# A change to a kernel

A Trainium2 kernel in raw Bass. Each change is traced through the code before it is run; then its result is given, and at the end why.

## The inputs

From the reference program:

~~~python
kernel_name = 'mk_recurrent_d2_jaxref_r8_03f8a8'
~~~

The reference program's inputs, by name, type and shape:

~~~text
L0_attn_x: float32 [8, 512, 128]
L0_attn_Wz: float32 [128, 128]
L0_attn_bz: float32 [128]
L0_attn_Wx: float32 [128, 128]
L0_attn_bx: float32 [128]
L0_attn_WB: float32 [128, 16]
L0_attn_bB: float32 [16]
L0_attn_WC: float32 [128, 16]
L0_attn_bC: float32 [16]
L0_attn_Wdt: float32 [128, 128]
L0_attn_bdt: float32 [128]
L0_attn_A_log: float32 [128, 16]
L0_attn_Wout: float32 [128, 128]
L0_attn_bout: float32 [128]
L0_ffn_router_w: float32 [8, 128]
L0_ffn_w1_w: float32 [8, 512, 128]
L0_ffn_w1_b: float32 [8, 512]
L0_ffn_w2_w: float32 [8, 128, 512]
L0_ffn_w2_b: float32 [8, 128]
L0_ffn_wg_w: float32 [8, 512, 128]
L0_ffn_wg_b: float32 [8, 512]
L1_attn_WQ: float32 [128, 128]
L1_attn_WK: float32 [128, 128]
L1_attn_WV: float32 [128, 128]
L1_ffn_w_ln1: float32 [128]
L1_ffn_Wq: float32 [128, 1024]
L1_ffn_Wkva: float32 [128, 48]
L1_ffn_Wkvb: float32 [16, 512]
L1_ffn_Wo: float32 [1024, 128]
L1_ffn_w_ln2: float32 [128]
L1_ffn_Wgate: float32 [128, 8]
L1_ffn_expert_bias: float32 [8]
L1_ffn_Wg: float32 [8, 128, 64]
L1_ffn_Wu: float32 [8, 128, 64]
L1_ffn_Wd: float32 [8, 64, 128]
L1_ffn_sWg: float32 [1, 128, 64]
L1_ffn_sWu: float32 [1, 128, 64]
L1_ffn_sWd: float32 [1, 64, 128]
~~~

## The kernel

This version passes the check below. Parts that the changes do not touch are left out, as marked.

~~~python
from contextlib import ExitStack
import numpy as np
import concourse.bass as bass
from concourse import mybir
ALU = mybir.AluOpType
ACT = mybir.ActivationFunctionType
AX = mybir.AxisListType.X
F32 = mybir.dt.float32
BF16 = mybir.dt.bfloat16
F32R = mybir.dt.float32r
U32 = mybir.dt.uint32
P = 128
B, L = 8, 512
J = L // P
NS = 16
E, FF = 8, 512
FT = FF // P
H, HP = 16, 8
ROPE, LAT = 32, 16
KD = ROPE + LAT + 1
I1 = 64
MT = E * I1 // P
EPS = 1e-5
MASKED = -1e30
T = B * J
NT = T * 2 + E
PASSES = 4
TP = NT // PASSES
XW = 3 * FF
XB = 2 * FF + P
WEIGHTS = [
# ... lines 32 to 36 left out
    ("before", [P, P]), ("ones", [P, P]), ("steps", [P, T]), ("tiles", [P, NT]),
# ... lines 38 to 42 left out
SETUP_ONLY = {"sel_bc", "sel_comb", "mask", "mask_t", "wq_nope_t", "wkvb_t", "wo_nope", "a_log", "bexp"}
LAYER0_ONLY = {"wexp", "before", "steps", "tiles", "router0"}
LATE = {"wexp", "cos", "sin", "wk", "wk_swap", "wq_swap", "wq1", "wk1", "wv1", "wg1", "wu1", "wd1", "ln1", "ln2", "one_row",
        "sel_den", "wlat", "router1", "bias1"}
BROADCAST = {"bout", "bias1"}
def two_layers(nc, x, w, out, xs, ys):
    with ExitStack() as ctx:
        def sb(name, shape, dt=F32):
            return ctx.enter_context(nc.sbuf_tensor(name, shape, dt))
        def sems(names, scope=ctx):
            return [scope.enter_context(nc.semaphore(n)) for n in names.split()]
        def sems_of_stage(names, scope, taken):
            first = setup_rows.num + 1 + len(taken)
            found = [scope.enter_context(nc.semaphore(n, num=first + i)) for i, n in enumerate(names.split())]
            taken += found
            return found
        c = {name: sb("c_" + name, shape) for name, shape in WEIGHTS
             if name not in SETUP_ONLY | LAYER0_ONLY}
        bank = [ctx.enter_context(nc.psum_tensor(f"bank{i}", [P, 2, L], F32)) for i in range(4)]
        def bk(i):
            return bank[i // 2][:, i % 2, :]
# ... lines 64 to 79 left out
        expert_of = only0.enter_context(nc.sbuf_tensor("expert_of", [P, NT], U32))
        bias16 = only0.enter_context(nc.sbuf_tensor("bias16", [3, E * XB], BF16))
        ones16 = only0.enter_context(nc.sbuf_tensor("ones16", [3, P], BF16))
        for name, shape in WEIGHTS:
            if name in LAYER0_ONLY:
                c[name] = only0.enter_context(nc.sbuf_tensor("c_" + name, shape, F32))
        rows_scattered, rows_gathered, late_in = sems("rows_scattered rows_gathered late_in")
        (setup_in, setup_mm, setup_act, setup_dve, setup_done, setup_bias, setup_rows) = sems(
            "setup_in setup_mm setup_act setup_dve setup_done setup_bias setup_rows")
        with ExitStack() as own:
            for name, shape in WEIGHTS:
                if name in SETUP_ONLY:
                    c[name] = own.enter_context(nc.sbuf_tensor("c_" + name, shape, F32))
            bias_part = own.enter_context(nc.sbuf_tensor("bias_part", [P, 3, E * XB // P], BF16))
            bias_rest = own.enter_context(nc.sbuf_tensor("bias_rest", [P, 2, E * XB // P], F32))
            with nc.Block() as block:
                @block.sync
                def _(sp):
                    for name, shape in WEIGHTS:
                        if name not in LATE:
                            src = w[name].partition_broadcast(P) if name in BROADCAST else w[name]
                            sp.dma_start(c[name][:, :], src).then_inc(setup_in, 16)
                    sp.wait_ge(setup_bias, 5)
                    for part in range(3):
                        sp.dma_start(bias16[part:part + 1, :], bias_part[:, part, :]).then_inc(setup_rows, 16)
                    sp.wait_ge(setup_rows, 48)
# ... lines 106 to 142 left out
                def _(act):
                    act.wait_ge(setup_in, 16 * (len(WEIGHTS) - len(LATE)))
                    nc.scalar.activation(neg_a[:], c["a_log"][:], ACT.Exp).then_inc(setup_act, 1)
                @block.tensor
                def _(pe):
                    pe.wait_ge(setup_in, 16 * (len(WEIGHTS) - len(LATE)))
                    for h in range(H):
                        nc.tensor.matmul(bk(0)[:, h * LAT:(h + 1) * LAT], c["wq_nope_t"][:, h * P:(h + 1) * P],
                                         c["wkvb_t"][:, h * LAT:(h + 1) * LAT], start=True, stop=True)
                    for h in range(H):
                        s, g = h % 4, h // 4
                        last = nc.tensor.matmul(bk(2)[32 * s:32 * s + LAT, g * P:(g + 1) * P],
                                                c["wkvb_t"][:, h * LAT:(h + 1) * LAT],
                                                c["wo_nope"][:, h * P:(h + 1) * P], start=True, stop=True)
                    last.then_inc(setup_mm, 1)
# ... lines 158 to 162 left out
        layer1(nc, sems_of_stage, bk, bank, c, x, ys, out, locals())
def chain_of(eng, sem):
    count = [0]
    def link(ins):
        count[0] += 1
        ins.then_inc(sem, 1)
        eng.wait_ge(sem, count[0])
    return link
def span(taken):
    return range(taken[0].num, taken[0].num + len(taken))
def flat(t):
    return t.rearrange("p a b -> p (a b)")
SCAN_SEMS = ("sc_copied sc_proj sc_dt_parts sc_dt_read sc_bc32 sc_bc16 sc_dt sc_u sc_tanh sc_a sc_spread sc_hc sc_added sc_yz sc_out_psum sc_done "
             "sc_act_chain sc_dve_chain")
def scan_tiles(nc, ctx):
    def sb(name, shape, dt=F32):
        return ctx.enter_context(nc.sbuf_tensor("sc_" + name, shape, dt))
    return dict(
        xn_t=sb("xn_t", [P, L]), relu_dt=sb("relu_dt", [P, L]), log_dt=sb("log_dt", [P, L]), dt=sb("dt", [P, L]),
        bc32=sb("bc32", [96, L]), r1=sb("r1", [96, L]), r2=sb("r2", [96, L]), mid=sb("mid", [96, L], BF16),
        bc16=sb("bc16", [96, L], BF16), z=sb("z", [P, L]), u=sb("u", [P, L]), a_bar=sb("a_bar", [P, 4, L]),
        ub=sb("ub", [P, L]), state=sb("state", [P, L]), hc=sb("hc", [P, 2, L]), y=sb("y", [P, L]), yz=sb("yz", [P, L]),
        rows=sb("rows", [P, J, P]))
class Scan:
    def __init__(self, nc, t, c, bk, s):
        self.nc, self.t, self.c, self.bk, self.s = nc, t, c, bk, s
        self.v = t["scan"]
    def copy_in(self, pool, batch):
        v, s = self.v, self.s
        self.nc.gpsimd.tensor_copy(v["xn_t"][:], self.t["xn_t_all"][:, bass.ds(batch * L, L)]).then_inc(s["sc_copied"], 1)
    def project(self, pe, what):
        mm, v, s, c, bk = self.nc.tensor.matmul, self.v, self.s, self.c, self.bk
        w, o, rows = {"dt": (c["wdt"], 6, P), "bc": (c["wbc"], 7, 96), "x": (c["wx"], 6, P), "z": (c["wz"], 7, P)}[what]
        if what == "dt":
            pe.wait_ge(s["sc_copied"], 1)
        elif what == "x":
            pe.wait_ge(s["sc_dt_read"], 1)
        elif what == "z":
            pe.wait_ge(s["sc_bc32"], 1)
        mm(bk(o)[0:rows, :], w[:], v["xn_t"][:], start=True, stop=True).then_inc(s["sc_proj"], 1)
    def spread(self, pe, n):
        mm, v, s, bk = self.nc.tensor.matmul, self.v, self.s, self.bk
        if n == 0:
            pe.wait_ge(s["sc_bc16"], 1)
            pe.wait_ge(s["sc_u"], 1)
            pe.wait_ge(s["sc_tanh"], 1)
        else:
            pe.wait_ge(s["sc_hc"], n)
        mm(bk(6), self.t["sel_bc"][:, n, :], v["bc16"][:], start=True, stop=True)
        mm(bk(7), self.t["sel_bc"][:, NS + n, :], v["bc16"][:], start=True, stop=True).then_inc(s["sc_spread"], 1)
    def project_out(self, pe):
        mm, v, s = self.nc.tensor.matmul, self.v, self.s
        pe.wait_ge(s["sc_yz"], 1)
        for j in range(J):
            last = mm(self.bk(6)[:, j * P:(j + 1) * P], v["yz"][:, j * P:(j + 1) * P], self.c["wout"][:], start=True, stop=True)
        last.then_inc(s["sc_out_psum"], 1)
    def take_bc(self, act):
        af, v, s = self.nc.scalar.activation, self.v, self.s
        act.wait_ge(s["sc_proj"], 2)
        af(v["bc32"][:], self.bk(7)[0:96, :], ACT.Identity, bias=self.c["bbc"][:]).then_inc(s["sc_act_chain"], 1)
        act.wait_ge(s["sc_act_chain"], 1)
        af(v["bc16"][:], v["bc32"][:], ACT.Copy).then_inc(s["sc_bc32"], 1)
    def take_dt(self, act):
        af, v, s, c = self.nc.scalar.activation, self.v, self.s, self.c
        act.wait_ge(s["sc_proj"], 2)
        af(v["log_dt"][:], self.bk(6), ACT.Abs, bias=c["bdt"][:]).then_inc(s["sc_act_chain"], 1)
        af(v["relu_dt"][:], self.bk(6), ACT.Relu, bias=c["bdt"][:]).then_inc(s["sc_dt_read"], 1)
        act.wait_ge(s["sc_act_chain"], 2)
        af(v["log_dt"][:], v["log_dt"][:], ACT.Exp, scale=-1.0).then_inc(s["sc_act_chain"], 1)
        act.wait_ge(s["sc_proj"], 3)
        af(v["z"][:], self.bk(7), ACT.Tanh, bias=self.t["half_bz"][:], scale=0.5).then_inc(s["sc_tanh"], 1)
    def logarithm(self, act):
        s, v = self.s, self.v
        act.wait_ge(s["sc_act_chain"], 3)
        self.nc.scalar.activation(v["log_dt"][:], v["log_dt"][:], ACT.Ln, bias=1.0).then_inc(s["sc_dt_parts"], 1)
    def decay(self, act, n):
        s, v = self.s, self.v
        if n == 0:
            act.wait_ge(s["sc_dt"], 1)
        if n >= 4:
            act.wait_ge(s["sc_hc"], n - 3)
        self.nc.scalar.activation(v["a_bar"][:, n % 4, :], v["dt"][:], ACT.Exp,
                                  scale=self.t["neg_a"][:, n:n + 1]).then_inc(s["sc_a"], 1)
    def add(self, eng, n):
        s, v = self.s, self.v
        eng.wait_ge(s["sc_hc"], n + 1)
        if n == 0:
            eng.tensor_copy(v["y"][:], v["hc"][:, 0, :]).then_inc(s["sc_added"], 1)
        else:
            eng.wait_ge(s["sc_added"], n)
            eng.tensor_tensor(v["y"][:], v["y"][:], v["hc"][:, n % 2, :], ALU.add).then_inc(s["sc_added"], 1)
    def split_bc(self, dve):
        ve, v, s = self.nc.vector, self.v, self.s
        self.link = link = chain_of(dve, s["sc_dve_chain"])
        dve.wait_ge(s["sc_bc32"], 1)
        link(ve.tensor_tensor(v["r1"][:], v["bc32"][:], v["bc16"][:], ALU.subtract))
        ve.tensor_copy(v["bc16"][32:64, :], v["r1"][32:64, :])
        link(ve.tensor_copy(v["mid"][:], v["r1"][:]))
        link(ve.tensor_tensor(v["r2"][:], v["r1"][:], v["mid"][:], ALU.subtract))
        ve.tensor_copy(v["bc16"][64:96, :], v["r2"][64:96, :]).then_inc(s["sc_bc16"], 1)
    def make_u(self, dve):
        ve, v, s = self.nc.vector, self.v, self.s
        dve.wait_ge(s["sc_dt_parts"], 1)
        ve.tensor_tensor(v["dt"][:], v["relu_dt"][:], v["log_dt"][:], ALU.add).then_inc(s["sc_dt"], 1)
        dve.wait_ge(s["sc_proj"], 4)
        dve.wait_ge(s["sc_dt"], 1)
        ve.scalar_tensor_tensor(v["u"][:], self.bk(6), self.c["bx"][:], v["dt"][:], ALU.add, ALU.mult).then_inc(s["sc_u"], 1)
    def step(self, dve, n):
        ve, v, s, link = self.nc.vector, self.v, self.s, self.link
        dve.wait_ge(s["sc_spread"], n + 1)
        if n == 0:
            dve.wait_ge(s["sc_u"], 1)
        link(ve.tensor_tensor(v["ub"][:], v["u"][:], self.bk(6), ALU.mult))
        dve.wait_ge(s["sc_a"], n + 1)
        if n >= 1:
            dve.wait_ge(s["sc_hc"], n)
        link(ve.tensor_tensor_scan(v["state"][:], v["a_bar"][:, n % 4, :], v["ub"][:], 0.0, ALU.mult, ALU.add))
        if n >= 2:
            dve.wait_ge(s["sc_added"], n - 1)
        ve.tensor_tensor(v["hc"][:, n % 2, :], v["state"][:], self.bk(7), ALU.mult).then_inc(s["sc_hc"], 1)
    def gate(self, dve):
        dve.wait_ge(self.s["sc_added"], NS)
        v = self.v
        self.nc.vector.scalar_tensor_tensor(v["yz"][:], v["z"][:], 1.0, v["y"][:], ALU.add, ALU.mult).then_inc(self.s["sc_yz"], 1)
    def finish(self, dve):
        dve.wait_ge(self.s["sc_out_psum"], 1)
        self.nc.vector.scalar_tensor_tensor(self.v["rows"][:], self.bk(6).rearrange("p (j d) -> p j d", j=J), 0.5,
                                            self.c["bout"][:].unsqueeze(1).to_broadcast([P, J, P]),
                                            ALU.mult, ALU.add).then_inc(self.s["sc_done"], 1)
        dve.wait_ge(self.s["sc_done"], 1)
def route(nc, sems_of_stage, bk, c, x, xs, t):
    xn_t_all, eps = t["xn_t_all"], t["eps"]
    taken = []
    with ExitStack() as own:
        def sb(name, shape, dt=F32):
            return own.enter_context(nc.sbuf_tensor(name, shape, dt))
# ... lines 299 to 325 left out
        with nc.Block() as block:
            @block.sync
            def _(sp):
                for b in range(B):
                    sp.dma_start(rows_all[:, b * J:(b + 1) * J, :], x_v[b]).then_inc(x_landed[b], 16)
                sp.wait_ge(s["zeroed"], 1)
                fill = xs.rearrange("(q p r) d -> q p (r d)", q=8, p=P)
                for q in range(8):
                    sp.dma_start(fill[q], zeros[:]).then_inc(s["filled"], 16)
                for name, _ in WEIGHTS:
                    if name in LATE:
                        src = t["w"][name].partition_broadcast(P) if name in BROADCAST else t["w"][name]
                        sp.dma_start(c[name][:, :], src).then_inc(t["late_in"], 16)
                sp.wait_ge(t["late_in"], 16 * len(LATE))
# ... lines 340 to 382 left out
            @block.gpsimd
            def _(pool):
                nc.gpsimd.memset(zeros[:], 0.0).then_inc(s["zeroed"], 1)
                pool.wait_ge(s["xnt_ready"], 1)
                scan.copy_in(pool, 0)
                pool.wait_ge(s["filled"], 16 * 8)
                pool.wait_ge(s["slots_ready"], 1)
                for i in range(T):
                    for k in range(2):
                        nc.gpsimd.indirect_dma_start(
                            out=xs, out_offset=bass.IndirectOffsetOnAxis(ap=t["slot2"][:, k, i:i + 1], axis=0),
                            in_=rows_all[:, i, :], in_offset=None).then_inc(scattered, 16)
                pool.wait_ge(scattered, 16 * 2 * T)
            @block.vector
            def _(dve):
# ... lines 398 to 420 left out
                for k in range(2):
                    link(v.scalar_tensor_tensor(chosen[:], rank[:], float(k), prob[:], ALU.is_equal, ALU.mult))
                    link(v.tensor_reduce(t["gate2"][:, k, 0:T].unsqueeze(2), chosen[:], AX, ALU.add))
                v.tensor_scalar(picked[:], rank[:], 1.5, None, ALU.is_lt).then_inc(s["picked_ready"], 1)
                dve.wait_ge(s["counts_psum"], 1)
                counts = bk(0)[:, 0:T * E].rearrange("p (i e) -> p e i", e=E)
# ... lines 427 to 464 left out
def experts0(nc, sems_of_stage, bk, c, xs, ys, t):
    wexp, bias16, ones16, expert_of = c["wexp"], t["bias16"], t["ones16"], t["expert_of"]
    taken = []
    with ExitStack() as own:
        def sb(name, shape, dt=F32):
            return own.enter_context(nc.sbuf_tensor(name, shape, dt))
# ... lines 471 to 478 left out
        with nc.Fori(0, PASSES) as b:
            with nc.Block() as block:
                @block.sync
                def _(sp):
                    half = TP // 2
                    for h, sem in enumerate(("rows_in", "rows2_in")):
                        rows = xs[bass.ds(b * (TP * P) + h * (half * P), half * P)]
                        sp.dma_start(xrow[:, h * half:(h + 1) * half, :], rows.rearrange("(m p) d -> p m d", p=P)).then_inc(s[sem], 16)
                    for h in range(2):
                        sp.wait_ge(s["yrow_ready"], (h + 1) * half)
                        rows = ys[bass.ds(b * (TP * P) + h * (half * P), half * P)]
                        sp.dma_start(rows.rearrange("(m p) d -> p m d", p=P), yrow[:, h * half:(h + 1) * half, :]).then_inc(s["y_out"], 16)
                    sp.wait_ge(s["y_out"], 32)
                @block.tensor
# ... lines 493 to 495 left out
                    def turn_rows(m):
                        if m == 0:
                            pe.wait_ge(s["rows_in"], 16)
                        if m == TP // 2:
                            pe.wait_ge(s["rows2_in"], 16)
                        if m >= 1:
                            pe.wait_ge(s["xcol_ready"], m)
                        nc.tensor.transpose(bk(6)[:, 0:P], xrow[:, m, :], c["ident"][:]).then_inc(s["xcol_psum"], 1)
                    def up(m):
                        pair = 2 * (m % 2)
                        experts[m] = pe.value_load(expert_of[0:1, bass.ds(b * TP + m, 1)], min_val=0, max_val=E - 1)
                        if m >= 2:
                            pe.wait_ge(s["hid_ready"], m - 1)
                        pe.wait_ge(s["xcol_ready"], m + 1)
                        for half, sem in ((0, "gate_psum"), (1, "up_psum")):
                            mm(bk(pair + half), ones16[:], bias16[:, bass.ds(experts[m] * XB + half * FF, FF)], start=True, stop=False)
                            mm(bk(pair + half), xcol[:, m % 3, :], wexp[:, bass.ds(experts[m] * XW + half * FF, FF)],
                               start=False, stop=True).then_inc(s[sem], 1)
                    def turn_hidden(m):
                        pe.wait_ge(s["hid_ready"], m + 1)
                        if m >= 2:
                            pe.wait_ge(s["hid_t_ready"], m - 1)
                        for f in range(FT):
                            last = nc.tensor.transpose(bk(4 + m % 2)[:, f * P:(f + 1) * P], hid[:, m % 2, f * P:(f + 1) * P], c["ident"][:])
                        last.then_inc(s["hid_t_psum"], 1)
                    def down(m):
                        pe.wait_ge(s["hid_t_ready"], m + 1)
                        if m >= 1:
                            pe.wait_ge(s["yrow_ready"], m)
                        mm(bk(7)[:, 0:P], ones16[:], bias16[:, bass.ds(experts[m] * XB + 2 * FF, P)], start=True, stop=False)
                        for f in range(FT):
                            last = mm(bk(7)[:, 0:P], hid_t[:, m % 2, f * P:(f + 1) * P],
                                      wexp[:, bass.ds(experts[m] * XW + (2 * FF + f * P), P)], start=False, stop=(f == FT - 1))
                        last.then_inc(s["down_psum"], 1)
# ... lines 530 to 543 left out
                    def take_rows(m):
                        act.wait_ge(s["xcol_psum"], m + 1)
                        if m >= 3:
                            act.wait_ge(s["up_psum"], m - 2)
                        af(xcol[:, m % 3, :], bk(6)[:, 0:P], ACT.Copy).then_inc(s["xcol_ready"], 1)
# ... lines 549 to 564 left out
                def _(dve):
                    v = nc.vector
                    for m in range(TP + 2):
                        if m < TP:
                            dve.wait_ge(s["up_psum"], m + 1)
                            dve.wait_ge(s["gel_ready"], m + 1)
                            if m >= 2:
                                dve.wait_ge(s["hid_t_psum"], m - 1)
                            v.tensor_tensor(hid[:, m % 2, :], bk(1 + 2 * (m % 2)), gel[:, m % 2, :], ALU.mult).then_inc(s["hid_ready"], 1)
                        if m >= 2:
                            dve.wait_ge(s["down_psum"], m - 1)
                            v.tensor_copy(yrow[:, m - 2, :], bk(7)[:, 0:P]).then_inc(s["yrow_ready"], 1)
            nc.all_engine_barrier(sems_to_clear=span(taken))
def top_two(v, dve, link, t, s, normalise):
    prob, small, gates, rank, cmp_a, cmp_b, c = (t[k] for k in "prob small gates rank cmp_a cmp_b c".split())
    n = prob.shape[1]
    def over(col):
        return small[:, :, col:col + 1].to_broadcast([P, n, E])
    link(v.tensor_reduce(small[:, :, 0:1], prob[:], AX, ALU.max))
    v.tensor_tensor(prob[:], prob[:], over(0), ALU.subtract).then_inc(s["shifted"], 1)
    dve.wait_ge(s["exp_ready"], 1)
    link(v.tensor_reduce(small[:, :, 1:2], prob[:], AX, ALU.add))
    link(v.reciprocal(small[:, :, 2:3], small[:, :, 1:2]))
    link(v.tensor_tensor(prob[:], prob[:], over(2), ALU.mult))
    other = prob[:].unsqueeze(2).to_broadcast([P, n, E, E])
# ... lines 590 to 603 left out
def layer1(nc, sems_of_stage, bk, bank, c, x, ys, out, t):
    vaug, wvo = t["vaug"], t["wvo"]
    taken = []
    with ExitStack() as own:
        def sb(name, shape, dt=F32):
            return own.enter_context(nc.sbuf_tensor(name, shape, dt))
# ... lines 610 to 655 left out
        q_stack = sb("q_stack", [P, 4, 2, L], F32R)
# ... lines 657 to 665 left out
        silu_g = [p1_t[:, 2, :], p1_t[:, 3, :]]
        rows_gathered = t["rows_gathered"]
        names = ("x_in xt_ready slot_copied moe0_ready silu0_ready var_ready rstd_ready xn_ready xnt_psum rrms_ready xr_ready xrt_psum "
                 "qkv_psum qk_ready v_ready kproj_psum lat_psum vaug_ready rope_used kk_ready kh_ready k_ready s1_psum max1_ready p1_ready pt_psum "
                 "pt_ready av1_psum s1_ready q_psum q_ready high_ready low_ready max_psum max_used nmt_psum nmt_ready "
                 "st_psum p_ready av_done o_ready den_psum recip_ready wide_ready rec_psum yn_ready att_psum x2_ready ssq_ready rrms2_ready "
                 "xm_ready xmt_psum xmt_ready logits_ready shifted exp_ready gates_ready parts_ready gates_psum gates_t_ready "
                 "g1_psum u1_psum comb_psum silu1_ready hm1_ready hm_ready logits_used moe_psum moe_ready silu_ready out_ready stored dve_chain pool_chain")
        s = dict(zip(names.split(), sems_of_stage(" ".join("l1_" + n for n in names.split()), own, taken)))
        s.update(zip(SCAN_SEMS.split(), sems_of_stage(" ".join("l1_" + n for n in SCAN_SEMS.split()), own, taken)))
        row_in = sems_of_stage(" ".join(f"l1_row_in{p}" for p in range(HP)), own, taken)
        scan = Scan(nc, t, c, bk, s)
        key_groups = (((0, 0),), ((1, 0), (3, 3 * P)), ((2, 0),))
        KG = len(key_groups)
        groups = (((3, 0),), ((2, 0), (0, 3 * P)), ((1, 0),))
        def quad_bank(g):
            return bk(4 + (g + 1) % 2)
        def fetch_x(batch):
            nc.sync.dma_start(xt_next[:], x[bass.ds(batch, 1)].rearrange("o (j p) d -> (o p) j d", p=P)).then_inc(s["x_in"], 16)
        def gather(pool, batch):
            nc.gpsimd.tensor_copy(slot_now[:], t["slot2"][:, :, bass.ds(batch * J, J)])
            nc.gpsimd.tensor_copy(gate_now[:], t["gate2"][:, :, bass.ds(batch * J, J)]).then_inc(s["slot_copied"], 1)
            pool.wait_ge(s["slot_copied"], 1)
            for j in range(J):
                for k in range(2):
                    nc.gpsimd.indirect_dma_start(
                        out=expert_out[:, k, j, :], out_offset=None, in_=ys,
                        in_offset=bass.IndirectOffsetOnAxis(ap=slot_now[:, k, j:j + 1], axis=0)).then_inc(rows_gathered, 16)
        def combine(dve, link, gathered):
            v = nc.vector
            dve.wait_ge(rows_gathered, gathered)
            for j in range(J):
                last = v.tensor_scalar(expert_out[:, 0, j, :], expert_out[:, 0, j, :], gate_now[:, 0, j:j + 1], None, ALU.mult)
            link(last)
            for j in range(J):
                last = v.scalar_tensor_tensor(expert_out[:, 0, j, :], expert_out[:, 1, j, :], gate_now[:, 1, j:j + 1],
                                              expert_out[:, 0, j, :], ALU.mult, ALU.add)
            last.then_inc(s["moe0_ready"], 1)
        def silu0(act):
            act.wait_ge(s["moe0_ready"], 1)
            nc.scalar.activation(grow0, expert_out[:, 0, :, :], ACT.Silu).then_inc(s["silu0_ready"], 1)
        def end_layer0(dve, link):
            v = nc.vector
            dve.wait_ge(s["silu0_ready"], 1)
            link(v.tensor_tensor(grow0, t["scan"]["rows"][:], grow0, ALU.mult))
            dve.wait_ge(s["x_in"], 16)
            link(v.tensor_tensor(xt_next[:], xt_next[:], grow0, ALU.add))
            for j in range(J):
                last = v.bn_stats(stats[:, j, :], xt_next[:, j, :])
            link(last)
            for j in range(J):
                last = v.bn_aggr(mv[:, j, :], stats[:, j, :])
            last.then_inc(s["var_ready"], 1)
        def inverse_roots(pool, link):
            g_ = nc.gpsimd
            pool.wait_ge(s["var_ready"], 1)
            link(g_.tensor_scalar(spread2[:], mv[:, :, 1], EPS, None, ALU.add))
            g_.tensor_tensor(rstd[:], spread2[:], t["minus_half"][:], ALU.pow).then_inc(s["rstd_ready"], 1)
            pool.wait_ge(s["rstd_ready"], 1)
            link(g_.tensor_tensor(spread2[:], rstd[:], rstd[:], ALU.mult))
            link(g_.tensor_tensor(spread2[:], spread2[:], mv[:, :, 1], ALU.mult))
            link(g_.tensor_scalar(spread2[:], spread2[:], EPS, None, ALU.add))
            g_.tensor_tensor(rrms[:], spread2[:], t["minus_half"][:], ALU.pow).then_inc(s["rrms_ready"], 1)
        def norm_rows(dve):
            v = nc.vector
            dve.wait_ge(s["rstd_ready"], 1)
            for j in range(J):
                last = v.tensor_scalar(xn[:, j, :], xt_next[:, j, :], mv[:, j, 0:1], rstd[:, j:j + 1], ALU.subtract, ALU.mult)
            last.then_inc(s["xn_ready"], 1)
            dve.wait_ge(s["xn_ready"], 1)
            dve.wait_ge(s["rrms_ready"], 1)
            v.tensor_tensor(xr[:], xn[:], rrms[:].unsqueeze(2).to_broadcast([P, J, P]), ALU.mult).then_inc(s["xr_ready"], 1)
        def rows_to_t(o_, rows, sem):
            for j in range(J):
                last = nc.tensor.transpose(bk(o_)[:, j * P:(j + 1) * P], rows[:, j, :], c["ident"][:])
            last.then_inc(s[sem], 1)
        def turn_norms(pe):
            pe.wait_ge(s["xn_ready"], 1)
            rows_to_t(7, xn, "xnt_psum")
            pe.wait_ge(s["xr_ready"], 1)
            rows_to_t(6, xr, "xrt_psum")
        def take_norms(act):
            act.wait_ge(s["xnt_psum"], 1)
            nc.scalar.activation(xn_t[:], bk(7), ACT.Copy)
            act.wait_ge(s["xrt_psum"], 1)
            nc.scalar.activation(xr_t[:], bk(6), ACT.Copy, scale=c["ln1"][:])
        with nc.Block() as block:
            @block.sync
            def _(sp):
                fetch_x(0)
            @block.gpsimd
            def _(pool):
                gather(pool, 0)
                inverse_roots(pool, chain_of(pool, s["pool_chain"]))
            @block.vector
            def _(dve):
                link = chain_of(dve, s["dve_chain"])
                combine(dve, link, 16 * 2 * J)
                end_layer0(dve, link)
                norm_rows(dve)
            @block.tensor
            def _(pe):
                turn_norms(pe)
            @block.scalar
            def _(act):
                silu0(act)
                take_norms(act)
        nc.all_engine_barrier(sems_to_clear=span(taken))
        with nc.Fori(0, B) as b:
            with nc.Block() as block:
                @block.sync
                def _(sp):
                    sp.wait_ge(s["xt_ready"], 1)
                    fetch_x(b + 1)
                    def maximum_rows(p):
                        sp.wait_ge(s["nmt_ready"], p + 1)
                        sp.wait_ge(s["low_ready"], p + 1)
                        for parity in range(2):
                            row = 64 * parity + KD - 1
                            sp.dma_start(q_stack[row:row + 1, p % 4, parity, :].bitcast(F32),
                                         neg_max_t[parity:parity + 1, p % 2, :].bitcast(F32)).then_inc(row_in[p], 16)
                    maximum_rows(0)
                    for p in range(HP):
                        if p + 1 < HP:
                            maximum_rows(p + 1)
                    sp.wait_ge(s["out_ready"], 1)
# ... lines 792 to 794 left out
                def _(pe):
# ... lines 796 to 798 left out
                    def keep_warm(bank_no, n):
                        for _ in range(n):
                            mm(bk(bank_no), t["sel_bc"][:, 0, :], t["sel_bc"][:, 0:J, :].rearrange("p a b -> p (a b)"), start=True, stop=True)
# ... lines 802 to 813 left out
                    def query(p):
                        if p <= 1:
                            pe.wait_ge(s["rope_used"], p + 1)
                        else:
                            pe.wait_ge(s["nmt_ready"], p - 1)
                        cols = slice(p * P, (p + 1) * P)
                        mm(bk(0), c["wq"][:, cols], xr_t[:], start=True, stop=True)
                        mm(bk(1), c["wq_swap"][:, cols], xr_t[:], start=True, stop=True).then_inc(s["q_psum"], 1)
                    def maxima(p, g):
                        if g == 0:
# ... lines 824 to 827 left out
                            if p == 0:
                                pe.wait_ge(s["kh_ready"], 1)
                            pe.wait_ge(s["high_ready"], p + 1)
                        for parity in range(2):
                            if g > 0:
                                pe.wait_ge(s["max_used"], 6 * p + 2 * g + parity - 1)
                            for i, at in groups[g]:
                                n = (i + 1) * P
# ... lines 836 to 840 left out
                    def turn_maxima(p):
                        pe.wait_ge(s["max_used"], 6 * (p + 1))
                        for i in range(J):
                            last = tr(bk(0)[0:2, i * P:(i + 1) * P], neg_max[:, p % 2, i, :], ident[:])
                        last.then_inc(s["nmt_psum"], 1)
                    def scores(n):
# ... lines 847 to 861 left out
                        last.then_inc(s["st_psum"], 1)
                    def weigh(n, parity):
                        p, kg = divmod(n, KG)
                        g = p // 2
# ... lines 866 to 877 left out
                    def denominators(g):
                        pe.wait_ge(s["o_ready"], g + 1)
                        for j in range(J):
                            last = mm(quad_bank(g)[:, 4 * j:4 * j + 4], o[:, g, j * P:(j + 1) * P], c["sel_den"][:],
                                      start=True, stop=True)
                        last.then_inc(s["den_psum"], 1)
                    def spread_reciprocals(g):
                        pe.wait_ge(s["wide_ready"], g + 1)
                        for j in range(J):
                            last = tr(quad_bank(g)[:, j * P:(j + 1) * P], rec_wide[:, j, :], ident[:])
                        last.then_inc(s["rec_psum"], 1)
# ... lines 889 to 949 left out
                    for g in range(4):
# ... lines 951 to 953 left out
                        if g == 0:
                            pe.wait_ge(s["p_ready"], KG * HP)
                        for j in range(J):
                            last = mm(bk(j)[:, 0:P], o[:, g, j * P:(j + 1) * P], wvo[:, g, :], start=(g == 0), stop=(g == 3))
# ... lines 958 to 966 left out
                    def up(n):
                        if n >= 3:
                            pe.wait_ge(s["hm1_ready"], n - 2)
                        a_ = 2 * (n % 3)
                        cols = slice(n * P, (n + 1) * P)
                        mm(bk(a_), c["wg1"][:, cols], xm_t[:], start=True, stop=True).then_inc(s["g1_psum"], 1)
                        if n == 2:
                            pe.wait_ge(s["logits_used"], 1)
                        mm(bk(a_ + 1), c["wu1"][:, cols], xm_t[:], start=True, stop=True).then_inc(s["u1_psum"], 1)
# ... lines 976 to 996 left out
                def _(act):
# ... lines 998 to 1004 left out
                    def high_parts(p):
                        act.wait_ge(s["q_ready"], p + 1)
                        if p >= 4:
                            act.wait_ge(s["st_psum"], KG * (p - 3))
                        for parity in range(2):
                            rows = slice(64 * parity, 64 * parity + 64)
                            last = af(q_stack[rows, p % 4, parity, :], q[rows, p % 2, :], ACT.Copy)
                        last.then_inc(s["high_ready"], 1)
                    def take_maxima(p):
                        act.wait_ge(s["nmt_psum"], p + 1)
                        if p >= 2:
                            act.wait_ge(row_in[p - 2], 32)
                        af(neg_max_t[:, p % 2, :], bk(0)[0:2, :], ACT.Copy).then_inc(s["nmt_ready"], 1)
                    def take_quad(g):
                        act.wait_ge(s["av_done"], 2 * KG * (g + 1))
                        af(o[:, g, :], quad_bank(g), ACT.Copy).then_inc(s["o_ready"], 1)
                    def exponentials(n):
                        act.wait_ge(s["st_psum"], n + 1)
                        if n >= 3:
                            act.wait_ge(s["av_done"], n - 2)
                        width = sum(L - kt * P for kt, _ in key_groups[n % KG])
                        af(probs[:, n % 3, :, 0:width], bank[1][:, :, 0:width], ACT.Exp, scale=0.125).then_inc(s["p_ready"], 1)
# ... lines 1027 to 1038 left out
                    for n in range(3):
                        scan.decay(act, n)
                    for p in range(HP):
                        exponentials(KG * p)
                        if p + 2 < HP:
                            high_parts(p + 2)
                        exponentials(KG * p + 1)
                        if p + 1 < HP:
                            take_maxima(p + 1)
                        if p % 2 == 0 and p >= 2:
                            take_quad(p // 2 - 1)
                        if 2 * p + 3 < NS:
# ... lines 1051 to 1069 left out
                    act.wait_ge(s["gates_psum"], 1)
                    af(gates_t[:], bk(4)[0:3 * E, :], ACT.Copy).then_inc(s["gates_t_ready"], 1)
                    act.wait_ge(s["ssq_ready"], 1)
                    act.wait_ge(s["moe_ready"], 1)
                    af(grow[:], x2, ACT.Silu).then_inc(s["silu_ready"], 1)
                    take_norms(act)
                @block.gpsimd
                def _(pool):
                    link = chain_of(pool, s["pool_chain"])
                    g_ = nc.gpsimd
                    scan.copy_in(pool, b + 1)
                    g_.tensor_copy(xt[:], xt_next[:]).then_inc(s["xt_ready"], 1)
                    def queries(p):
                        pool.wait_ge(s["rope_used"], p + 2)
                        if p >= 2:
                            pool.wait_ge(s["low_ready"], p - 1)
                        g_.tensor_tensor(q[:, p % 2, :], qc[:, p % 2, :], qs[:, p % 2, :], ALU.add).then_inc(s["q_ready"], 1)
                    def widen(g):
                        pool.wait_ge(s["recip_ready"], g + 1)
                        if g >= 1:
                            pool.wait_ge(s["rec_psum"], g)
                        g_.tensor_copy(rec_wide[:].rearrange("p j (k r) -> p j k r", k=4),
                                       rec[:].unsqueeze(3).to_broadcast([P, J, 4, 32])).then_inc(s["wide_ready"], 1)
                    queries(0)
                    queries(1)
                    gather(pool, b + 1)
                    queries(2)
                    for p in range(HP):
                        scan.add(pool, 2 * p)
                        if p + 3 < HP:
                            queries(p + 3)
                        if p % 2 == 0 and p >= 2:
                            widen(p // 2 - 1)
                        scan.add(pool, 2 * p + 1)
                    widen(3)
                    pool.wait_ge(s["ssq_ready"], 1)
                    link(g_.tensor_scalar(mean_sq[:], ssq[:], 1.0 / P, EPS, ALU.mult, ALU.add))
                    g_.tensor_tensor(rrms2[:], mean_sq[:], t["minus_half"][:], ALU.pow).then_inc(s["rrms2_ready"], 1)
                    inverse_roots(pool, link)
                @block.vector
                def _(dve):
                    link = chain_of(dve, s["dve_chain"])
                    v = nc.vector
                    dve.wait_ge(s["qkv_psum"], 2)
                    v.tensor_copy(flat(v1[:]), bk(4)).then_inc(s["v_ready"], 1)
                    dve.wait_ge(s["kproj_psum"], 1)
                    v.tensor_tensor(qc[:, 0, :], bk(0), c["cos"][:], ALU.mult)
                    v.scalar_tensor_tensor(qs[:, 0, :], bk(1), c["one_row"][:], c["sin"][:], ALU.add, ALU.mult).then_inc(s["rope_used"], 1)
                    dve.wait_ge(s["rope_used"], 1)
                    v.tensor_tensor(kk[:], qc[:, 0, :], qs[:, 0, :], ALU.add).then_inc(s["kk_ready"], 1)
                    dve.wait_ge(s["lat_psum"], 1)
                    v.tensor_copy(vaug[:, :, 0:LAT], bk(5)[:, 0:J * LAT].rearrange("p (j f) -> p j f", j=J)).then_inc(s["vaug_ready"], 1)
                    def rope(p):
                        dve.wait_ge(s["q_psum"], p + 1)
                        if p >= 2:
                            dve.wait_ge(s["q_ready"], p - 1)
                        v.tensor_tensor(qc[:, p % 2, :], bk(0), c["cos"][:], ALU.mult)
                        v.tensor_tensor(qs[:, p % 2, :], bk(1), c["sin"][:], ALU.mult).then_inc(s["rope_used"], 1)
                    def low_parts(p):
                        dve.wait_ge(s["high_ready"], p + 1)
                        for parity in range(2):
                            rows = slice(64 * parity, 64 * parity + 64)
                            other = slice(64 - 64 * parity, 128 - 64 * parity)
                            last = v.tensor_tensor(q_stack[other, p % 4, parity, :], q[rows, p % 2, :],
                                                   q_stack[rows, p % 4, parity, :].bitcast(F32), ALU.subtract)
                        last.then_inc(s["low_ready"], 1)
                    def reduce_maxima(p, g):
                        if p >= 2 and g == 0:
                            dve.wait_ge(s["nmt_psum"], p - 1)
                        for parity in range(2):
                            dve.wait_ge(s["max_psum"], 6 * p + 2 * g + parity + 1)
                            for i, at in groups[g]:
                                last = v.tensor_reduce(neg_max[:, p % 2, i, parity:parity + 1], bank[0][:, parity, at:at + (i + 1) * P],
                                                       AX, ALU.max, negate=True)
                            last.then_inc(s["max_used"], 1)
                    def reciprocals(g):
                        dve.wait_ge(s["den_psum"], g + 1)
                        if g >= 1:
                            dve.wait_ge(s["wide_ready"], g)
                        v.reciprocal(rec[:], quad_bank(g)[:, 0:4 * J].rearrange("p (j k) -> p j k", j=J)).then_inc(s["recip_ready"], 1)
                    def normalise(g):
                        dve.wait_ge(s["rec_psum"], g + 1)
                        v.tensor_tensor(o[:, g, :], o[:, g, :], quad_bank(g), ALU.mult).then_inc(s["yn_ready"], 1)
                    dve.wait_ge(s["kk_ready"], 1)
                    rope(0)
                    for i in range(J):
                        dve.wait_ge(s["s1_psum"], i + 1)
                        last = v.tensor_reduce(neg_max1[:, i:i + 1], bk(2 + i)[:, 0:(i + 1) * P], AX, ALU.max, negate=True)
                    link(last)
                    v.tensor_scalar(neg_max1[:], neg_max1[:], float(P) ** -0.5, None, ALU.mult).then_inc(s["max1_ready"], 1)
                    rope(1)
                    dve.wait_ge(s["kh_ready"], 1)
                    v.tensor_tensor(k_low[:], kk[:], k_high[:].bitcast(F32), ALU.subtract).then_inc(s["k_ready"], 1)
                    for g in range(3):
                        reduce_maxima(0, g)
                    low_parts(0)
                    scan.split_bc(dve)
                    rope(2)
                    low_parts(1)
                    reduce_maxima(1, 0)
                    dve.wait_ge(s["p1_ready"], J)
                    link(v.reciprocal(rden1[:], den1[:]))
                    dve.wait_ge(s["av1_psum"], 1)
                    v.tensor_tensor(srow[:], bk(4).rearrange("p (j d) -> p j d", j=J),
                                    rden1[:].unsqueeze(2).to_broadcast([P, J, P]), ALU.mult).then_inc(s["s1_ready"], 1)
                    scan.make_u(dve)
                    for p in range(HP):
                        if p % 2 == 0 and p >= 4:
                            normalise(p // 2 - 2)
                        if p + 1 < HP:
                            reduce_maxima(p + 1, 1)
                            reduce_maxima(p + 1, 2)
                        scan.step(dve, 2 * p)
                        if p + 2 < HP:
                            low_parts(p + 2)
                        if p + 3 < HP:
                            rope(p + 3)
                        scan.step(dve, 2 * p + 1)
                        if p % 2 == 0 and p >= 2:
                            reciprocals(p // 2 - 1)
                        if p + 2 < HP:
                            reduce_maxima(p + 2, 0)
                    normalise(2)
                    reciprocals(3)
                    scan.gate(dve)
                    combine(dve, link, (b + 1) * (16 * 2 * J) + 16 * 2 * J)
                    normalise(3)
                    dve.wait_ge(s["att_psum"], 1)
                    for h in range(2):
                        last = v.tensor_tensor(x2[:, 2 * h:2 * h + 2, :], xn[:, 2 * h:2 * h + 2, :], bank[h][:, :, 0:P], ALU.add)
                    last.then_inc(s["x2_ready"], 1)
                    scan.finish(dve)
                    dve.wait_ge(s["x2_ready"], 1)
                    dve.wait_ge(s["rrms2_ready"], 1)
                    v.tensor_tensor(xm, x2, rrms2[:].unsqueeze(2).to_broadcast([P, J, P]), ALU.mult).then_inc(s["xm_ready"], 1)
                    dve.wait_ge(s["logits_ready"], 1)
                    v.tensor_tensor(prob[:], bk(5)[:, 0:J * E].rearrange("p (j e) -> p j e", j=J),
                                    c["bias1"][:].unsqueeze(1).to_broadcast([P, J, E]), ALU.add).then_inc(s["logits_used"], 1)
                    dve.wait_ge(s["logits_used"], 1)
                    top_two(v, dve, link, dict(prob=prob, small=small, rank=rank, gates=gates, cmp_a=cmp_a, cmp_b=cmp_b, c=c),
                            s, normalise=True)
                    dve.wait_ge(s["gates_ready"], 1)
                    link(v.tensor_copy(gate16[:, :, 0:E], gates[:]))
                    v.tensor_copy(gate_parts[:, :, 0:E], gate16[:, :, 0:E])
                    link(v.tensor_tensor(gate_rest[:], gates[:], gate16[:, :, 0:E], ALU.subtract))
                    link(v.tensor_copy(gate16[:, :, E:], gate_rest[:]))
                    v.tensor_copy(gate_parts[:, :, E:2 * E], gate16[:, :, E:])
                    v.tensor_tensor(gate_parts[:, :, 2 * E:], gate_rest[:], gate16[:, :, E:], ALU.subtract).then_inc(s["parts_ready"], 1)
                    for n in range(MT + 1):
                        dve.wait_ge(s["u1_psum"], n + 1)
# ... lines 1220 to 1233 left out
def shape_tables():
    rows = np.arange(P)
    lane = rows % 64
    freq = (1.0 / np.float32(100000.0) ** (np.arange(0, ROPE, 2, dtype=np.float32) / np.float32(ROPE))).astype(np.float32)
    angle = np.outer(np.arange(L, dtype=np.float32), freq).astype(np.float32)
    cos, sin = np.zeros((P, L), np.float32), np.zeros((P, L), np.float32)
    for r in rows:
        if lane[r] < ROPE:
            cos[r] = np.cos(angle[:, lane[r] // 2])
# ... lines 1243 to 1245 left out
        elif lane[r] == KD - 1:
            sin[r] = 1.0
    one_row = (lane == KD - 1).astype(np.float32)[:, None]
    part = np.arange(96) % 32
    sel_bc = part[:, None] == np.arange(32)[None, :]
    lower = np.tile((np.arange(E)[None, :] < np.arange(E)[:, None]).reshape(1, E * E), (P, 1))
    sel_den = rows[:, None] == 32 * np.arange(4)[None, :] + LAT
    tile_col = np.arange(MT * P)
    sel_comb = np.arange(3 * E)[:, None] % E == tile_col[None, :] // I1
    tables = {
        "ident": np.eye(P), "sel_bc": sel_bc, "mask": np.where(rows[None, :] > rows[:, None], MASKED, 0.0),
        "mask_t": np.where(rows[:, None] > rows[None, :], MASKED, 0.0), "cos": cos, "sin": sin, "one_row": one_row,
        "before": rows[:, None] < rows[None, :], "ones": np.ones((P, P)),
        "steps": np.tile(np.arange(T) * P, (P, 1)), "tiles": np.tile(np.arange(NT), (P, 1)),
# ... lines 1260 to 1262 left out
    def column(a):
        return a.reshape(-1, 1)
    def padded(a, width):
        return np.concatenate([a, np.zeros((*a.shape[:-1], width - a.shape[-1]), a.dtype)], axis=-1)
# ... lines 1267 to 1275 left out
    def experts_in(routed, shared):
        r = routed.transpose(1, 0, 2).reshape(P, E * I1)
        return np.concatenate([r, padded(shared[0], P)], axis=1)
# ... lines 1279 to 1300 left out
def kernel(**inputs):
# ... lines 1302 to 1309 left out
    x_ap = nc.dram_tensor("in_x", padded_x.shape, F32, kind="ExternalInput").ap()
    w = {}
    for name, _ in WEIGHTS:
        arrays["in_" + name] = np.ascontiguousarray(given[name])
        w[name] = nc.dram_tensor("in_" + name, given[name].shape, F32, kind="ExternalInput").ap()
    out = nc.dram_tensor("out", x.shape, F32, kind="ExternalOutput").ap()
    xs = nc.dram_tensor("sorted_in", (NT * P, P), F32, kind="Internal").ap()
    ys = nc.dram_tensor("sorted_out", (NT * P, P), F32, kind="Internal").ap()
# ... lines 1318 to 1321 left out
~~~

## The check

Each version is built for the chip and then run in the instruction-level simulator with its race detector on. The run must end, and the outputs must be finite and agree with the reference within bounds. A version can fail by a data race, a semaphore race, a deadlock, NaN or inf, wrong values, a read of memory that it has not written, or a refusal by the build. The simulator fills memory that was never written with NaN and refuses most reads of bytes that still belong to an earlier tile.

## Change 1, to the kernel above

~~~diff
--- before.py
+++ after.py
@@ -735,6 +735,14 @@
             dve.wait_ge(s["xn_ready"], 1)
             dve.wait_ge(s["rrms_ready"], 1)
             v.tensor_tensor(xr[:], xn[:], rrms[:].unsqueeze(2).to_broadcast([P, J, P]), ALU.mult).then_inc(s["xr_ready"], 1)
+        def low_parts(eng, p):
+            eng.wait_ge(s["high_ready"], p + 1)
+            for parity in range(2):
+                rows = slice(64 * parity, 64 * parity + 64)
+                other = slice(64 - 64 * parity, 128 - 64 * parity)
+                last = eng.tensor_tensor(q_stack[other, p % 4, parity, :], q[rows, p % 2, :],
+                                         q_stack[rows, p % 4, parity, :].bitcast(F32), ALU.subtract)
+            last.then_inc(s["low_ready"], 1)
         def rows_to_t(o_, rows, sem):
             for j in range(J):
                 last = nc.tensor.transpose(bk(o_)[:, j * P:(j + 1) * P], rows[:, j, :], c["ident"][:])
@@ -1095,6 +1103,8 @@
                     gather(pool, b + 1)
                     queries(2)
                     for p in range(HP):
+                        if p + 2 < HP:
+                            low_parts(pool, p + 2)
                         scan.add(pool, 2 * p)
                         if p + 3 < HP:
                             queries(p + 3)
@@ -1125,14 +1135,6 @@
                             dve.wait_ge(s["q_ready"], p - 1)
                         v.tensor_tensor(qc[:, p % 2, :], bk(0), c["cos"][:], ALU.mult)
                         v.tensor_tensor(qs[:, p % 2, :], bk(1), c["sin"][:], ALU.mult).then_inc(s["rope_used"], 1)
-                    def low_parts(p):
-                        dve.wait_ge(s["high_ready"], p + 1)
-                        for parity in range(2):
-                            rows = slice(64 * parity, 64 * parity + 64)
-                            other = slice(64 - 64 * parity, 128 - 64 * parity)
-                            last = v.tensor_tensor(q_stack[other, p % 4, parity, :], q[rows, p % 2, :],
-                                                   q_stack[rows, p % 4, parity, :].bitcast(F32), ALU.subtract)
-                        last.then_inc(s["low_ready"], 1)
                     def reduce_maxima(p, g):
                         if p >= 2 and g == 0:
                             dve.wait_ge(s["nmt_psum"], p - 1)
@@ -1162,10 +1164,10 @@
                     v.tensor_tensor(k_low[:], kk[:], k_high[:].bitcast(F32), ALU.subtract).then_inc(s["k_ready"], 1)
                     for g in range(3):
                         reduce_maxima(0, g)
-                    low_parts(0)
+                    low_parts(dve, 0)
                     scan.split_bc(dve)
                     rope(2)
-                    low_parts(1)
+                    low_parts(dve, 1)
                     reduce_maxima(1, 0)
                     dve.wait_ge(s["p1_ready"], J)
                     link(v.reciprocal(rden1[:], den1[:]))
@@ -1180,8 +1182,6 @@
                             reduce_maxima(p + 1, 1)
                             reduce_maxima(p + 1, 2)
                         scan.step(dve, 2 * p)
-                        if p + 2 < HP:
-                            low_parts(p + 2)
                         if p + 3 < HP:
                             rope(p + 3)
                         scan.step(dve, 2 * p + 1)
~~~

### Trace

1. The diff, hunk by hunk.
   - Hunk 1 adds `low_parts(eng, p)` at `layer1` level. It waits `high_ready` at p+1, reads `q` slot p%2 and `q_stack` slot p%4, writes the other 64 partitions of `q_stack`, and increments `low_ready`.
   - Hunk 2 has Pool call `low_parts(pool, p + 2)` at the head of each trip p = 0..5, before `scan.add(pool, 2 * p)`.
   - Hunk 3 removes the Vector-local definition.
   - Hunk 4 passes `dve` for p = 0 and 1.
   - Hunk 5 removes the Vector calls for p = 2..7 and their `high_ready` waits.

2. Names and counts. The printed line `q_stack = sb("q_stack", [P, 4, 2, L], F32R)` stands in `layer1`'s scope, and `q` is used by Pool, ACT and Vector closures there. `eng.tensor_tensor(out, a, b, op)` is the form `add` already uses on `pool`. `low_ready` gets 2 increments from Vector and 6 from Pool, total 8 = HP, matching the last wait, `p + 1` = 8 in `maximum_rows(7)`. The clear at the end of the pass is untouched as printed.

3. Are the operands legal on Pool? All three lie in SBUF, so the ban on PSUM is not touched. For parity 0 the inputs are `q[0:64]` and `q_stack[0:64]`, with output `q_stack[64:128]`; for parity 1 the halves swap. Both inputs start at one partition, and the access patterns take partitions from dim 0. The output is F32R and starts 64 partitions away from the inputs. The Trainium skill's GPSIMD page describes each core as working on its own 16 partitions and does not say whether a Pool instruction may write a different half, nor whether Pool writes F32R. No printed line refuses it, so this remains an uncertainty rather than a finding.

4. Does Pool read `q` before it is complete? At p = 0, `low_parts(pool, 2)` reads slot 0, written by `queries(2)` just before on the same engine. The skill warns that consecutive Pool instructions do not order the cores. The wait here is `high_ready` >= 3, whose increment follows `act.wait_ge(s["q_ready"], p + 1)` with p = 2, and `q_ready` is the completion of `queries(2)`. The same wait covers ACT's write of the high half. At p = 3, `low_parts(5)` needs `high_ready` 6, hence `q_ready` 6, hence `queries(5)` from trip 2. The last call, p = 5, `low_parts(7)`, rests on `queries(7)` from trip 4.

5. Can a later `queries` overwrite what `low_parts` reads? Trip 0 then runs `queries(3)` into slot 1, while `low_parts(2)` read slot 0. `queries(3)` waits `low_ready` >= 2, the Vector `low_parts(1)`. Trip 1's `queries(4)` into slot 0 waits `low_ready` >= 3, which is Pool's own `low_parts(2)`. Trip 4's `queries(7)` waits 6, `low_parts(5)`. The WAR on `q` holds across cores because a semaphore is waited on.

6. `q_stack` slot reuse: `low_parts(4)` writes slot 0 again. `high_parts(4)` first waits `st_psum` >= 3, all three score groups of p = 0, and `low_parts(4)` waits `high_ready` 5 behind it. For p = 7 the wait is 12, all scores through p = 3. The DMA of the maximum rows writes row 48 or 112, inside the high half Pool reads; `sp.wait_ge(s["low_ready"], p + 1)` holds it back until Pool is done.

7. Only the second of the two Pool instructions increments. Does `low_ready` also cover the first? They write disjoint parity planes. The skill states each Q7 handles its queue in strict FIFO order, and a core starts instruction N+1 after finishing its share of N; an instruction completes when all eight cores are done. The second's completion therefore implies the first's.

8. Two engines now increment `low_ready`. Could Pool's third increment land before Vector's second and satisfy `maximum_rows(1)` early? Pool's first needs `high_ready` 3. `high_parts(2)` stands in ACT's loop, after `for n in range(3): scan.decay(act, n)`, and `decay` at n = 0 waits `sc_dt` >= 1. Vector increments `sc_dt` in `make_u`, after `low_parts(dve, 1)`; VectorE is strict FIFO. There are also chained waits between, such as `link(v.reciprocal(rden1[:], den1[:]))`. So the order is 1, 2 on Vector, then 3..8 on Pool: each value has one meaning.

9. Deadlock. Trip p on Pool now blocks until `high_parts(p+2)`, which ACT reaches after `exponentials(3p)`. What stalls behind it on Pool? `add(2p)` first. `step(n)` waits `sc_added` >= n-1, so `add(2p)` is first needed by `step(2p+2)`, in Vector trip p+1. Before the change, Vector itself waited for `high_parts(p+2)` between `step(2p)` and `step(2p+1)`, so `exponentials(3p)` cannot depend on anything from `step(2p+1)` on, the hidden PE order included. `step(2p)` needs `add(2p-2)`, from Pool trip p-1. `queries(p+3)` already sat behind `rope(p+3)`, which came after the same wait. `widen` at p = 2 and 4 follows `queries(5)` and `queries(7)`; at p = 6 there is no new block. No new cycle arises.

10. What ordering did the removed Vector waits supply? `rope(p+3)` overwrites `qc` and `qs` and has its own wait, `q_ready` >= p+2. `reduce_maxima(p+2, 0)` waits `nmt_psum` >= p+1 before reusing the `neg_max` slot. `step`, `reciprocals` and `normalise` wait on their own semaphores for banks 4 to 7. None reads `q` or `q_stack`.

11. The other side: did a reader of `low_ready` use it as proof of Vector progress? `maximum_rows(p)` also waits `nmt_ready` >= p+1, which needs `max_used` 6(p+1), reduced on Vector in trip p-1, later than the old `low_parts(p)` in trip p-2. `queries(p+3)` waits `rope_used` p+5, also later on Vector. `scores` is partly left out; its row data must come through `row_in[p]`, which carries the same progress.

12. Weighing. No race, early count or cycle follows from the printed lines. The riskiest new access is Pool's read of `q` directly behind its own `queries`, closed by `eng.wait_ge(s["high_ready"], p + 1)` through ACT's `q_ready` wait. What remains is a possible build refusal of the half-shifted F32R output on Pool, which no line supports. The forecast is a pass.

Verdict before the run: it passes the check (chance of passing: 80 in 100).

### Result

The version failed with a data race.

~~~text
RaceCondition: Serialization hazard (Pool instruction with Q7 core 4 reading SBUF partitions 64-79 then Pool instruction with Q7 core 0 reading SBUF partitions 64-79): the earlier instruction completes at semaphore $101 >= 256 and engine Pool has only waited for $101 >= 128 when the current instruction issues; two Q7 cores both reading, or both writing, the same 16 SBUF partitions at the same time can corrupt data and hang the Pool engine (seen on trn2 hardware). Make the Pool engine wait for the earlier instruction's completion before it issues the current one.
Earlier instruction:
I-4374 :  PL DMACopy out=[dt.float32@expert_out_set+896:[[1024, 128], [1, 128]]] in=[dt.float32@sorted_out_set:[[128, 9216], [1, 128]], dt.uint32@slot_now_set+7:[[8, 128], [1, 1]], R[Pool_last_index_4372]] queue=qPoolDynamic mode=Copy oob_is_err=True cce_op=AluOpType.bypass single_packet=False ant_dge_precooked=False  update:S[rows_gathered]+=16
Current instruction:
I-4380 :  PL TensorTensor out=[dt.float32r@q_stack_set+2560:[[4096, 64], [1, 512]]] in=[dt.float32@q_set+65536:[[1024, 64], [1, 512]], dt.float32@q_stack_set+264704:[[4096, 64], [1, 512]]] op=AluOpType.subtract  update:S[l1_low_ready]++1
~~~

## Trying a fix

The earlier instruction is a DMA of `gather(pool, b + 1)`, whose core 4 reads `slot_now` on partitions 64-79. The current one is parity 1 of the new `low_parts(pool, 2)`: its inputs start at partition 64, so core 0 reads 64-79. The first gather gives 16 * 2 * J = 128, the second 256. `high_ready` proves `queries(2)` complete, not those DMAs. The same shift meets the full-height `add`s beside it: `sc_hc` orders neither the `add` behind `low_parts` nor, in later trips, `low_parts` behind the previous `add`. Of the trips that call `low_parts`, `widen` runs in 2 and 4. The repair puts Pool's own completion waits on both sides: `rows_gathered`, `sc_added` at 2p and `wide_ready` before, `low_ready` at p+3 after. Waits in Pool's loop leave the Vector calls alone.

~~~diff
--- before.py
+++ after.py
@@ -1103,7 +1103,13 @@
                     gather(pool, b + 1)
                     queries(2)
+                    pool.wait_ge(rows_gathered, (b + 1) * (16 * 2 * J) + 16 * 2 * J)
                     for p in range(HP):
                         if p + 2 < HP:
+                            if p >= 1:
+                                pool.wait_ge(s["sc_added"], 2 * p)
+                            if p >= 3:
+                                pool.wait_ge(s["wide_ready"], (p - 1) // 2)
                             low_parts(pool, p + 2)
+                            pool.wait_ge(s["low_ready"], p + 3)
                         scan.add(pool, 2 * p)
                         if p + 3 < HP:
~~~

Every full-height Pool instruction and gather is now complete before the shifted reads and writes, and the shifted pair before the next `add`. Each wait names work Pool has already issued, so no cycle is added; counts reach 2p, (p-1)//2 and p+3 exactly, and no increment changes. The remaining risks are the first parity's instruction, which carries no increment of its own, and values of the F32R output on Pool, which the race stopped short of testing. Chance of passing: 84 in 100.

The patched version passed the check.

The pass confirms that the added Pool waits close the reported race and expose no further fault; the patched version was not run on a chip. It cures the fault and keeps `low_parts` on Pool. The `wide_ready` wait adds little: `add(2p-1)` follows `widen` on the same cores. "Work Pool has already issued" is loose: `low_ready` also counts Vector's two. Pool gives up overlap with its gathers. No wait was tested alone.

## Why change 1 failed

The rule comes from the message and the settled core mapping: a Pool compute instruction counts its Q7 cores from the operand's start partition, and two cores must not both read, or both write, the same 16 partitions at once. Before the change Vector did the half-shifted subtractions, so Pool's printed neighbours kept one mapping. The message says the hazard was seen on trn2.

The trace in hindsight. No step visited `gather(pool, b + 1)` as a neighbour of the new instructions. Among Pool's instructions, step 4 looked only at the `queries` calls and asked about data: who wrote `q`, and is it complete. The gather and `low_parts` share no tensor, so that question could not find the pair.

Step 3 came closest. It noted inputs at `q[64:128]` and the Q7 cores' 16-partition shares, then left the matter as a question of legality. The slice `rows = slice(64 * parity, 64 * parity + 64)` beside the 128-partition operands of `gather`, `add` and `widen` showed a changed core assignment, and the printed Pool body had no wait on `rows_gathered`. The runs also show that the build accepted the operands, F32R output included, and that the values stayed within bounds.

Step 7's ordering of the two halves holds; the patched version passed with no wait between them. Step 12's "No race" was false, and so was its choice of the read of `q` behind `queries` as the riskiest access. The counts in steps 5, 6 and 8 hold.

To carry over. When an operation on part of the partitions moves to Pool, map each SBUF operand to Q7 cores from its start partition. Compare it with the unfinished Pool instructions before and after it, indirect DMAs included, even where no tensor is shared. Where two different cores would both read, or both write, the same 16 partitions, Pool has to have waited for the earlier instruction's completion.
